# A change to a kernel

A Trainium2 kernel in raw Bass. Each change is traced through the code before it is run; then its result is given, and at the end why.

## The inputs

From the reference program:

~~~python
kernel_name = 'mk_dlrm_tower_d1_rec_r8_6a60c3'
~~~

The reference program's inputs, by name, type and shape:

~~~text
dense_ctx: float32 [512, 16]
ids: int32 [512, 39]
tbl_0: float32 [125000, 16]
tbl_1: float32 [1000, 16]
tbl_2: float32 [1000, 16]
tbl_3: float32 [1250, 16]
tbl_4: float32 [1250, 16]
tbl_5: float32 [1000, 16]
tbl_6: float32 [125000, 16]
tbl_7: float32 [125000, 16]
tbl_8: float32 [1250, 16]
tbl_9: float32 [1250, 16]
tbl_10: float32 [12500, 16]
tbl_11: float32 [1000, 16]
tbl_12: float32 [12500, 16]
tbl_13: float32 [125000, 16]
tbl_14: float32 [1250, 16]
tbl_15: float32 [1250, 16]
tbl_16: float32 [1000, 16]
tbl_17: float32 [1250, 16]
tbl_18: float32 [125000, 16]
tbl_19: float32 [1000, 16]
tbl_20: float32 [1000, 16]
tbl_21: float32 [1000, 16]
tbl_22: float32 [12500, 16]
tbl_23: float32 [1250, 16]
tbl_24: float32 [1250, 16]
tbl_25: float32 [1250, 16]
tbl_26: float32 [125000, 16]
tbl_27: float32 [1250, 16]
tbl_28: float32 [1000, 16]
tbl_29: float32 [125000, 16]
tbl_30: float32 [125000, 16]
tbl_31: float32 [12500, 16]
tbl_32: float32 [12500, 16]
tbl_33: float32 [1250, 16]
tbl_34: float32 [125000, 16]
tbl_35: float32 [1250, 16]
tbl_36: float32 [1000, 16]
tbl_37: float32 [1000, 16]
tbl_38: float32 [12500, 16]
W_top1: float32 [400, 512]
b_top1: float32 [512]
W_top2: float32 [512, 256]
b_top2: float32 [256]
W_top3: float32 [256, 1]
L0_rec_f0: float32 [1521, 128]
L0_rec_f1: float32 [4992, 128]
L0_rec_f2: float32 [4992, 128]
~~~

## The kernel

This version passes the check below.

~~~python
import numpy as np
import concourse.bass as bass
from concourse import mybir
from contextlib import ExitStack
B, F, D, M = 512, 39, 16, 128
P = 128
BLOCKS = B // P
TB = P // D
CHUNKS = 4
TILES = 4
CPOS = TILES * P
CB = TILES * TB
LO = 64
KX = LO + F
SH = 3
NT = 7
NSHIFT = (F + 1) // 2
PR = SH * F
FG = 4
NG = 10
ZF = TB * F
ZC = ZF + TB
PAD = 2 * TB
H1, H2 = 512, 256
DC = 16
def fields(g):
    return range(FG * g, min(FG * (g + 1), F))
ACT_GROUPS = [g for g in range(NG) if g % 2 == 0]
DVE_GROUPS = [g for g in range(NG) if g % 2 == 1]
NA, ND = len(ACT_GROUPS), len(DVE_GROUPS)
DVE_FIELDS = sum(len(fields(g)) for g in DVE_GROUPS)
SLOTS = TILES * NG
T_SLOT = {2: 0, 4: 1, 6: 2, 8: 3}
X0T_SLOT = 12
REP_SLOT = 13
ROLL_SLOT = {14 + 2 * t: t for t in range(NT)}
L0_SLOT = {19 + 2 * t: t for t in range(NT)}
X1_SLOT = 33
def program(nc, ids, tables, w0a, w0b, w1, w2, wt1, bt1, wt2, bt2, wt3, ctx_t, sel_d, selt_d, ident_d, mask_d, out):
    f32 = mybir.dt.float32
    f32r = mybir.dt.float32r
    i32 = mybir.dt.int32
    ALU = mybir.AluOpType
    ACT = mybir.ActivationFunctionType
    AX = mybir.AxisListType
    stack = ExitStack()
    with stack:
        def sb(name, shape, dt=f32):
            return stack.enter_context(nc.sbuf_tensor(name, shape, dt))
        def pb(name):
            return stack.enter_context(nc.psum_tensor(name, [P, 512], f32))
        def sem(name):
            return stack.enter_context(nc.semaphore(name))
        w1h = sb("w1h", [P, F, M], f32r)
        w1l = sb("w1l", [P, F, M], f32r)
        w2s = sb("w2s", [P, F, M])
        z_all = sb("z_all", [P, F, PAD + B])
        w1raw = z_all[:, :, :].rearrange("p f b -> p (f b)")[:, 0:F * M]
        w0braw = z_all[0:PR, :, :].rearrange("p f b -> p (f b)")[:, F * M:F * M + NT * M]
        selraw = z_all[0:KX, :, :].rearrange("p f b -> p (f b)")[:, 7000:7000 + (NT + 1) * PR]
        seltraw = z_all[0:KX, :, :].rearrange("p f b -> p (f b)")[:, 8000:8000 + F + 1]
        w0s = sb("w0s", [PR, NT, M])
        x1h = sb("x1h", [P, 2, CPOS], f32r)
        x1l = sb("x1l", [P, 2, CPOS], f32r)
        xs = sb("xs", [P, P, D], f32r)
        sel = sb("sel", [KX, NT + 1, PR], f32r)
        selt = sb("selt", [KX, F + 1], f32r)
        ident = sb("ident", [P, P])
        mask = sb("mask", [P, TB])
        bdiag = sb("bdiag", [P, TILES, ZC])
        x0t = sb("x0t", [P, 2, TILES, F + 1])
        cur1 = sb("cur1", [P, TILES, M])
        acc = sb("acc", [P, 2, M])
        fold = sb("fold", [P, 2, FG * M])
        psum_a = sb("psum_a", [P, 2, M])
        out0 = sb("out0", [P, B])
        out1 = sb("out1", [P, PAD + B])
        idx = sb("idx", [P, F], i32)
        b1c = sb("b1c", [P, H1 // P])
        b2c = sb("b2c", [P, H2 // P])
        w3c = sb("w3c", [P, H2 // P])
        ctx_sb = sb("ctx_sb", [DC, B])
        yrow = sb("yrow", [1, B])
        arena = sb("arena", [P, 22528 // 4])
        prod = arena[:, 0:2560].rearrange("p (s f m) -> p s f m", s=5, f=FG)
        rep = arena[0:PR, 2560:3072]
        z = arena[0:PR, 3072:4608].rearrange("p (s n) -> p s n", s=3)
        emb = arena[:, 4608:4608 + F * D].rearrange("p (f d) -> p f d", d=D)
        wt1_sb = arena[:, 0:2048].rearrange("p (k n) -> p k n", k=4)
        wt2_sb = arena[:, 2048:3072].rearrange("p (k n) -> p k n", k=4)
        h1 = arena[:, 3072:5120].rearrange("p (k n) -> p k n", k=4)
        out2 = arena[:, 5120:5632]
        h2 = fold
        ya = [pb("ya0"), pb("ya1")]
        yd = [pb("yd0"), pb("yd1")]
        roll = [pb("roll0"), pb("roll1")]
        c0 = pb("c0")
        misc = pb("misc")
        idx_in = sem("idx_in")
        const_in = sem("const_in")
        w1_in = sem("w1_in")
        late_in = sem("late_in")
        mlp_in = sem("mlp_in")
        emb_in = sem("emb_in")
        out_done = sem("out_done")
        pads_zero = sem("pads_zero")
        startup = sem("startup")
        sel_ready = sem("sel_ready")
        w0_ready = sem("w0_ready")
        w1h_ready = sem("w1h_ready")
        w1l_ready = sem("w1l_ready")
        emb_used = sem("emb_used")
        t_start = sem("t_start")
        misc_full = sem("misc_full")
        misc_free = sem("misc_free")
        xs_hi = sem("xs_hi")
        xs_ready = sem("xs_ready")
        x0t_ready = sem("x0t_ready")
        rep_full = sem("rep_full")
        rep_ready = sem("rep_ready")
        roll_full = sem("roll_full")
        z_ready = sem("z_ready")
        l0_done = sem("l0_done")
        x1_hi = sem("x1_hi")
        x1_ready = sem("x1_ready")
        ya_full = sem("ya_full")
        ya_free = sem("ya_free")
        yd_full = sem("yd_full")
        yd_free = sem("yd_free")
        prod_ready = sem("prod_ready")
        prod_free = sem("prod_free")
        acc_step = sem("acc_step")
        fold_step = sem("fold_step")
        asum_ready = sem("asum_ready")
        bdiag_ready = sem("bdiag_ready")
        cur1_ready = sem("cur1_ready")
        z_in = sem("z_in")
        o2_full = sem("o2_full")
        o2_ready = sem("o2_ready")
        h1_full = sem("h1_full")
        h1_ready = sem("h1_ready")
        h2_full = sem("h2_full")
        h2_ready = sem("h2_ready")
        y_full = sem("y_full")
        y_ready = sem("y_ready")
        block = stack.enter_context(nc.Block())
        def misc_base(bt, k):
            return bt * (5 * CHUNKS + 4) + 5 + 5 * k
        def misc_use(bt, k, what, n=0):
            extra = 4 if k == CHUNKS - 1 else 0
            at = {"t": 1 + n, "x0t": 2 + extra, "z": (0, 1 + extra, 3 + extra, 4 + extra)[n]}[what]
            return misc_base(bt, k) + at
        def z_use(bt, k, q, last):
            if last and k == CHUNKS - 1:
                return misc_base(bt, k) + q
            return misc_use(bt, k, "z", q)
        FLUSH = 5 + (BLOCKS - 1) * (5 * CHUNKS + 4) + 5 * (CHUNKS - 1) + TILES
        @block.sync
        def _(sp):
            sp.dma_start(idx[:], ids[0:P, :]).then_inc(idx_in, 16)
            sp.dma_start(selraw, sel_d).then_inc(const_in, 16)
            sp.dma_start(seltraw, selt_d).then_inc(const_in, 16)
            sp.dma_start(ident[:], ident_d).then_inc(const_in, 16)
            sp.dma_start(mask[:], mask_d).then_inc(const_in, 16)
            sp.dma_start(w0s[:].rearrange("p t m -> p (t m)"), w0a).then_inc(const_in, 16)
            sp.dma_start(w0braw, w0b).then_inc(const_in, 16)
            sp.dma_start(w1raw.rearrange("p (f m) -> p f m", m=M), w1.rearrange("(f g) m -> g f m", g=M)).then_inc(w1_in, 16)
            sp.dma_start(w2s[:], w2.rearrange("(f g) m -> g f m", g=M)).then_inc(late_in, 16)
            sp.dma_start(b1c[:], bt1).then_inc(late_in, 16)
            sp.dma_start(b2c[:], bt2).then_inc(late_in, 16)
            sp.dma_start(w3c[:], wt3).then_inc(late_in, 16)
            sp.dma_start(ctx_sb[:], ctx_t).then_inc(late_in, 16)
            with sp.Fori(0, BLOCKS - 1) as bt:
                sp.wait_ge(emb_in, bt * (16 * F) + 16 * F)
                sp.dma_start(idx[:], ids[bass.ds(bt * P + P, P), :]).then_inc(idx_in, 16)
            sp.wait_ge(cur1_ready, BLOCKS * 16 + 2)
            sp.wait_ge(x1_ready, BLOCKS * CHUNKS)
            sp.dma_start(wt1_sb[:, 0:3, :], wt1[0:3 * P, :].rearrange("(k p) n -> p k n", p=P)).then_inc(mlp_in, 16)
            sp.dma_start(wt1_sb[0:DC, 3, :], wt1[3 * P:3 * P + DC, :]).then_inc(mlp_in, 16)
            sp.dma_start(wt2_sb, wt2.rearrange("(k p) n -> p k n", p=P)).then_inc(mlp_in, 16)
            sp.wait_ge(y_ready, 1)
            sp.dma_start(out.rearrange("b o -> o b"), yrow[:]).then_inc(out_done, 16)
            sp.wait_ge(out_done, 16)
        @block.gpsimd
        def _(pool):
            def gather(f):
                nc.gpsimd.indirect_dma_start(emb[:, f, :], None, tables[f],
                                             bass.IndirectOffsetOnAxis(ap=idx[:, f:f + 1], axis=0)).then_inc(emb_in, 16)
            nc.gpsimd.memset(xs[32:LO, :, :].bitcast(f32), 0.0).then_inc(pads_zero, 1)
            pool.wait_ge(idx_in, 16)
            for f in range(F):
                gather(f)
            def tile_sum(tau, q, extra):
                s = q % 2
                steps = NA + 1
                for j in range(1, NA):
                    pool.wait_ge(prod_ready, tau * NA + j + 1)
                    if j == 1:
                        last = nc.gpsimd.tensor_tensor(fold[:, s, :], prod[:, 0, :, :].rearrange("p f m -> p (f m)"),
                                                       prod[:, 1, :, :].rearrange("p f m -> p (f m)"), ALU.add)
                        last.then_inc(fold_step, 1)
                    else:
                        pool.wait_ge(fold_step, tau * steps + j - 1)
                        last = nc.gpsimd.tensor_tensor(fold[:, s, :], fold[:, s, :],
                                                       prod[:, j, :, :].rearrange("p f m -> p (f m)"), ALU.add)
                        last.then_inc(fold_step, 1)
                    extra()
                pool.wait_ge(fold_step, tau * steps + NA - 1)
                pool.sem_inc(prod_free, NA)
                nc.gpsimd.tensor_tensor(fold[:, s, 0:2 * M], fold[:, s, 0:2 * M], fold[:, s, 2 * M:4 * M],
                                        ALU.add).then_inc(fold_step, 1)
                pool.wait_ge(fold_step, tau * steps + NA)
                pool.wait_ge(cur1_ready, tau + 1)
                nc.gpsimd.tensor_tensor(psum_a[:, s, :], fold[:, s, 0:M], fold[:, s, M:2 * M], ALU.add)\
                    .then_inc(asum_ready, 1)
                pool.sem_inc(fold_step, 1)
            def block_body(bt, last):
                queue = [] if last else list(range(F))
                every = 0
                def extra():
                    if queue:
                        gather(queue.pop(0))
                if not last:
                    pool.wait_ge(idx_in, bt * 16 + 32)
                    pool.wait_ge(emb_used, bt + 1)
                for t in range(CHUNKS * TILES):
                    tile_sum(bt * 16 + t, t % TILES, extra)
            with pool.Fori(0, BLOCKS - 1) as bt:
                block_body(bt, False)
            block_body(BLOCKS - 1, True)
        @block.scalar
        def _(act):
            act.sem_inc(ya_free, 2)
            act.sem_inc(misc_free, 1)
            act.wait_ge(const_in, 16 * 6)
            nc.scalar.activation(sel[:].rearrange("p t r -> p (t r)"), selraw, ACT.Copy).then_inc(sel_ready, 1)
            nc.scalar.activation(selt[:], seltraw, ACT.Copy).then_inc(sel_ready, 1)
            act.wait_ge(w1_in, 16)
            nc.scalar.activation(w1h[:].rearrange("p f m -> p (f m)"), w1raw, ACT.Copy).then_inc(w1h_ready, 1)
            def t_hi(n, use, j):
                act.wait_ge(misc_full, use + 1)
                act.wait_ge(pads_zero, 1)
                nc.scalar.activation(xs[0:F, :, 4 * j:4 * j + 4], misc[0:F, :].rearrange("p (d b) -> p b d", d=4), ACT.Copy)\
                    .then_inc(xs_hi, 1)
            def x0t_out(c, par, use, first=False):
                act.wait_ge(misc_full, use + 1)
                if not first:
                    act.wait_ge(yd_free, (c - 1) * (TILES * ND) + 2)
                nc.scalar.activation(x0t[:, par, :, :].rearrange("p q f -> p (q f)"), misc[:, 0:TILES * (F + 1)],
                                     ACT.Copy).then_inc(x0t_ready, 1)
                act.wait_ge(x0t_ready, c + 1)
                act.sem_inc(misc_free, 1)
            def rep_out(c):
                act.wait_ge(rep_full, c + 1)
                act.wait_ge(z_ready, c * NT)
                nc.scalar.activation(rep, roll[0][0:PR, :], ACT.Copy).then_inc(rep_ready, 1)
            def x1_hi_out(c, par):
                act.wait_ge(l0_done, c * NT + NT)
                nc.scalar.activation(x1h[:, par, :], c0[:], ACT.Copy).then_inc(x1_hi, 1)
            def z_out(col, use, cnt):
                act.wait_ge(misc_full, use + 1)
                nc.scalar.activation(z_all[:, :, bass.ds(col, TB)].rearrange("p f b -> p b f"),
                                     misc[:, 0:ZF].rearrange("p (b f) -> p b f", f=F), ACT.Copy).then_inc(z_in, 1)
                nc.scalar.activation(out1[:, bass.ds(col, TB)], misc[:, ZF:ZC], ACT.Copy).then_inc(z_in, 1)
                act.wait_ge(z_in, cnt)
                act.sem_inc(misc_free, 1)
            def products(tau, k, q, j):
                g = ACT_GROUPS[j]
                n = tau * NA + j
                bank = ya[(q * NA + j) % 2]
                act.wait_ge(ya_full, n + 1)
                act.wait_ge(prod_free, n + 1)
                for i, f in enumerate(fields(g)):
                    last = nc.scalar.activation(prod[:, j, i, :], bank[:, i * M:(i + 1) * M], ACT.Copy,
                                                scale=x0t[:, k % 2, q, f:f + 1])
                last.then_inc(prod_ready, 1)
                act.wait_ge(prod_ready, n + 1)
                act.sem_inc(ya_free, 1)
            for j in range(4):
                t_hi(j, j, j)
            x0t_out(0, 0, 4, first=True)
            rep_out(0)
            x1_hi_out(0, 0)
            def block_body(bt, last):
                for k in range(CHUNKS):
                    ahead = not (last and k == CHUNKS - 1)
                    c = bt * CHUNKS + k
                    par = (k + 1) % 2
                    for n in range(SLOTS):
                        q, g = divmod(n, NG)
                        tau = bt * 16 + (k * TILES + q)
                        if g == 1:
                            z_out(bt * P + (k * TILES + q) * TB, z_use(bt, k, q, last), tau * 2 + 2)
                        if ahead and k == CHUNKS - 1 and n - 1 in T_SLOT:
                            j = T_SLOT[n - 1]
                            t_hi(0, misc_use(bt, k, "t", j), j)
                        if ahead and n == X0T_SLOT + 1:
                            x0t_out(c + 1, par, misc_use(bt, k, "x0t"))
                        if ahead and n == REP_SLOT + 1:
                            rep_out(c + 1)
                        if ahead and n == X1_SLOT:
                            x1_hi_out(c + 1, par)
                        if g in ACT_GROUPS:
                            products(tau, k, q, ACT_GROUPS.index(g))
            with act.Fori(0, BLOCKS - 1) as bt:
                block_body(bt, False)
            block_body(BLOCKS - 1, True)
            for i in range(2):
                z_out(B + i * TB, FLUSH + i, 2 * (BLOCKS * 16 + 1 + i))
            act.wait_ge(late_in, 16 * 5)
            for i in range(H1 // P):
                act.wait_ge(h1_full, i + 1)
                nc.scalar.activation(h1[:, i, :], [ya[0], yd[0], ya[1], yd[1]][i][:], ACT.Relu, bias=b1c[:, i:i + 1])\
                    .then_inc(h1_ready, 1)
            for i in range(H2 // P):
                act.wait_ge(h2_full, i + 1)
                nc.scalar.activation(h2[:, i, :], roll[i][:], ACT.Relu, bias=b2c[:, i:i + 1]).then_inc(h2_ready, 1)
        @block.vector
        def _(dve):
            nc.vector.memset(cur1[:, 2:4, :], 0.0).then_inc(startup, 1)
            nc.vector.memset(acc[:, 1, :], 0.0).then_inc(startup, 1)
            nc.vector.memset(psum_a[:, 1, :], 0.0).then_inc(startup, 1)
            nc.vector.memset(bdiag[:, 2:4, :], 0.0).then_inc(startup, 1)
            dve.wait_ge(startup, 4)
            dve.sem_inc(cur1_ready, 1)
            dve.sem_inc(asum_ready, 1)
            dve.sem_inc(bdiag_ready, 2)
            dve.sem_inc(yd_free, 2)
            dve.sem_inc(prod_free, NA)
            dve.wait_ge(const_in, 16 * 6)
            for q in range(TILES):
                nc.vector.tensor_copy(bdiag[:, q, ZF:ZC], mask[:]).then_inc(startup, 1)
            nc.vector.tensor_tensor(w0s[:].rearrange("p t m -> p (t m)"), w0s[:].rearrange("p t m -> p (t m)"), w0braw,
                                    ALU.add).then_inc(w0_ready, 1)
            dve.wait_ge(w1h_ready, 1)
            nc.vector.tensor_tensor(w1l[:].rearrange("p f m -> p (f m)"), w1raw,
                                    w1h[:].rearrange("p f m -> p (f m)").bitcast(f32), ALU.subtract).then_inc(w1l_ready, 1)
            def t_lo(n, j):
                dve.wait_ge(xs_hi, n)
                nc.vector.tensor_tensor(xs[LO:KX, :, 4 * j:4 * j + 4], misc[0:F, :].rearrange("p (d b) -> p b d", d=4),
                                        xs[0:F, :, 4 * j:4 * j + 4].bitcast(f32), ALU.subtract).then_inc(xs_ready, 1)
                dve.wait_ge(xs_ready, n)
                dve.sem_inc(misc_free, 1)
            def pair_products(c, t):
                dve.wait_ge(rep_ready, c + 1)
                dve.wait_ge(roll_full, c * NT + t + 1)
                if t >= 3:
                    dve.wait_ge(l0_done, c * NT + t - 2)
                nc.vector.tensor_tensor(z[:, t % 3, :], roll[(t + 1) % 2][0:PR, :], rep, ALU.mult).then_inc(z_ready, 1)
            def x1_lo_out(c, par, sample):
                dve.wait_ge(x1_hi, c + 1)
                nc.vector.tensor_tensor(x1l[:, par, :], c0[:], x1h[:, par, :].bitcast(f32), ALU.subtract)
                nc.vector.tensor_reduce(out0[:, bass.ds(sample, CB)], c0[:].rearrange("p (b d) -> p b d", d=D),
                                        AX.X, ALU.add).then_inc(x1_ready, 1)
            def combine(tau, q):
                dve.wait_ge(asum_ready, tau + 2)
                nc.vector.tensor_tensor(cur1[:, q, :], acc[:, q % 2, :], psum_a[:, q % 2, :], ALU.add).then_inc(cur1_ready, 1)
            def make_bdiag(c, tau, k, q):
                dve.wait_ge(x0t_ready, c + 1)
                dve.wait_ge(misc_full, 0 + 1)
                xt = x0t[:, k % 2, q, 0:F].unsqueeze(1).broadcast_to([P, TB, F])
                mk = mask[:].unsqueeze(2).broadcast_to([P, TB, F])
                nc.vector.tensor_tensor(bdiag[:, q, 0:ZF].rearrange("p (b f) -> p b f", f=F), xt, mk, ALU.mult)\
                    .then_inc(bdiag_ready, 1)
            def accumulate(tau, k, q, j):
                g = DVE_GROUPS[j]
                n = tau * ND + j
                bank = yd[(q * ND + j) % 2]
                step = tau * DVE_FIELDS + (fields(g)[0] - FG * (j + 1))
                dve.wait_ge(yd_full, n + 1)
                for i, f in enumerate(fields(g)):
                    s = x0t[:, k % 2, q, f:f + 1]
                    y = bank[:, i * M:(i + 1) * M]
                    a = acc[:, q % 2, :]
                    if j == 0 and i == 0:
                        last = nc.vector.tensor_scalar(a, y, s, None, ALU.mult)
                    else:
                        dve.wait_ge(acc_step, step + i)
                        last = nc.vector.scalar_tensor_tensor(out=a, in0=y, scalar=s, in1=a, op0=ALU.mult, op1=ALU.add)
                    last.then_inc(acc_step, 1)
                dve.wait_ge(acc_step, step + len(fields(g)))
                dve.sem_inc(yd_free, 1)
            for j in range(4):
                t_lo(j + 1, j)
            for t in range(NT):
                pair_products(0, t)
            x1_lo_out(0, 0, 0)
            def block_body(bt, last):
                for k in range(CHUNKS):
                    ahead = not (last and k == CHUNKS - 1)
                    c = bt * CHUNKS + k
                    for n in range(SLOTS):
                        q, g = divmod(n, NG)
                        tau = bt * 16 + (k * TILES + q)
                        if g == 0:
                            dve.wait_ge(z_in, tau * 2)
                            make_bdiag(c, tau, k, q)
                        if g == 8:
                            combine(tau - 1, (q - 1) % TILES)
                        if ahead and k == CHUNKS - 1 and n - 1 in T_SLOT:
                            t_lo(bt * 4 + 4 + T_SLOT[n - 1] + 1, T_SLOT[n - 1])
                        if ahead and n - 2 in ROLL_SLOT:
                            pair_products(c + 1, ROLL_SLOT[n - 2])
                        if ahead and n == X1_SLOT + 1:
                            x1_lo_out(c + 1, (k + 1) % 2, bt * P + (k + 1) * CB)
                        if g in DVE_GROUPS:
                            accumulate(tau, k, q, DVE_GROUPS.index(g))
            with dve.Fori(0, BLOCKS - 1) as bt:
                block_body(bt, False)
            block_body(BLOCKS - 1, True)
            combine(BLOCKS * 16 - 1, 3)
            dve.wait_ge(o2_full, 1)
            nc.vector.tensor_copy(out2, c0[:]).then_inc(o2_ready, 1)
            dve.wait_ge(y_full, 1)
            nc.vector.tensor_copy(yrow[:], misc[0:1, :]).then_inc(y_ready, 1)
        @block.tensor
        def _(pe):
            mm = nc.tensor.matmul
            def transpose_embeddings(j, use):
                pe.wait_ge(misc_free, use + 1)
                pe.sem_inc(t_start, 1)
                for i in range(4):
                    d = 4 * j + i
                    last = nc.tensor.transpose(misc[0:F, i * P:(i + 1) * P], emb[:, :, d], ident[:])
                last.then_inc(misc_full, 1)
            def x0t_mm(bt1, k, use):
                pe.wait_ge(xs_ready, bt1 * 4 + 4)
                pe.wait_ge(misc_free, use + 1)
                xv = xs[0:KX, :, :].rearrange("p b d -> p (b d)")
                for q in range(TILES):
                    last = mm(misc[:, q * (F + 1):(q + 1) * (F + 1)], xv[:, k * CPOS + q * P:k * CPOS + (q + 1) * P],
                              selt[:], start=True, stop=True)
                last.then_inc(misc_full, 1)
            def select_mm(bank, s, k):
                xv = xs[0:KX, :, :].rearrange("p b d -> p (b d)")
                return mm(bank[0:PR, :], sel[:, s, :], xv[:, k * CPOS:(k + 1) * CPOS], start=True, stop=True)
            def rep_mm(c, k):
                pe.wait_ge(z_ready, c * NT)
                select_mm(roll[0], NT, k).then_inc(rep_full, 1)
            def roll_mm(c, t, k):
                if t == 1:
                    pe.wait_ge(rep_ready, c + 1)
                if t >= 2:
                    pe.wait_ge(z_ready, c * NT + t - 1)
                select_mm(roll[(t + 1) % 2], t, k).then_inc(roll_full, 1)
            def l0_mm(c, t):
                if t == 0:
                    pe.wait_ge(x1_ready, c)
                pe.wait_ge(z_ready, c * NT + t + 1)
                mm(c0[:], w0s[:, t, :], z[:, t % 3, :], start=(t == 0), stop=(t == NT - 1)).then_inc(l0_done, 1)
            def l1_mm(tau, k, q, g):
                f0, nf = fields(g)[0], len(fields(g))
                par = k % 2
                hi = x1h[:, par, q * P:(q + 1) * P]
                lo = x1l[:, par, q * P:(q + 1) * P]
                wh = w1h[:, f0:f0 + nf, :].rearrange("p f m -> p (f m)")
                wl = w1l[:, f0:f0 + nf, :].rearrange("p f m -> p (f m)")
                if g in ACT_GROUPS:
                    j = ACT_GROUPS.index(g)
                    bank, free, full, n = ya[(q * NA + j) % 2], ya_free, ya_full, tau * NA + j
                else:
                    j = DVE_GROUPS.index(g)
                    bank, free, full, n = yd[(q * ND + j) % 2], yd_free, yd_full, tau * ND + j
                pe.wait_ge(free, n + 1)
                o = bank[:, 0:nf * M]
                mm(o, hi, wh, start=True, stop=False)
                mm(o, hi, wl, start=False, stop=False)
                mm(o, lo, wh, start=False, stop=True).then_inc(full, 1)
            def z_mm(slot, q, use):
                pe.wait_ge(misc_free, use + 1)
                pe.wait_ge(bdiag_ready, slot + 1)
                pe.wait_ge(cur1_ready, slot + 1)
                mm(misc[:, 0:ZC], cur1[:, q, :], bdiag[:, q, :], start=True, stop=True).then_inc(misc_full, 1)
            pe.wait_ge(const_in, 16 * 6)
            pe.wait_ge(pads_zero, 1)
            pe.wait_ge(emb_in, 16 * F)
            for j in range(4):
                transpose_embeddings(j, j)
            pe.sem_inc(emb_used, 1)
            pe.wait_ge(sel_ready, 2)
            x0t_mm(0, 0, 4)
            rep_mm(0, 0)
            pe.wait_ge(w0_ready, 1)
            roll_mm(0, 0, 0)
            roll_mm(0, 1, 0)
            for t in range(NT):
                l0_mm(0, t)
                if t + 2 < NT:
                    roll_mm(0, t + 2, 0)
            pe.wait_ge(w1h_ready, 1)
            pe.wait_ge(w1l_ready, 1)
            pe.wait_ge(startup, 8)
            def block_body(bt, last):
                for k in range(CHUNKS):
                    ahead = not (last and k == CHUNKS - 1)
                    c = bt * CHUNKS + k
                    nk = (k + 1) % CHUNKS
                    nbt = bt + 1 if k == CHUNKS - 1 else bt
                    pe.wait_ge(x1_ready, c + 1)
                    for n in range(SLOTS):
                        q, g = divmod(n, NG)
                        tau = bt * 16 + (k * TILES + q)
                        if g == 0:
                            z_mm(tau, (q - 2) % TILES, z_use(bt, k, q, last))
                        if ahead and k == CHUNKS - 1 and n in T_SLOT:
                            if T_SLOT[n] == 0:
                                pe.wait_ge(emb_in, bt * (16 * F) + 32 * F)
                            transpose_embeddings(T_SLOT[n], misc_use(bt, k, "t", T_SLOT[n]))
                        if ahead and n == X0T_SLOT:
                            x0t_mm(nbt, nk, misc_use(bt, k, "x0t"))
                            if k == CHUNKS - 1:
                                pe.sem_inc(emb_used, 1)
                        if ahead and n == REP_SLOT:
                            rep_mm(c + 1, nk)
                        if ahead and n in ROLL_SLOT:
                            roll_mm(c + 1, ROLL_SLOT[n], nk)
                        if ahead and n in L0_SLOT:
                            l0_mm(c + 1, L0_SLOT[n])
                        l1_mm(tau, k, q, g)
            with pe.Fori(0, BLOCKS - 1) as bt:
                block_body(bt, False)
            block_body(BLOCKS - 1, True)
            for i in range(2):
                z_mm(BLOCKS * 16 + i, 2 + i, FLUSH + i)
            pe.wait_ge(late_in, 16 * 5)
            pe.wait_ge(z_in, 2 * (BLOCKS * 16 + 2))
            for f in range(F):
                last = mm(c0[:], w2s[:, f, :], z_all[:, f, PAD:], start=(f == 0), stop=(f == F - 1))
            last.then_inc(o2_full, 1)
            pe.wait_ge(mlp_in, 16 * 3)
            pe.wait_ge(yd_free, BLOCKS * 16 * ND + 2)
            pe.wait_ge(ya_free, BLOCKS * 16 * NA + 2)
            banks = [ya[0], yd[0], ya[1], yd[1]]
            for i in range(H1 // P):
                cols = slice(i * P, (i + 1) * P)
                mm(banks[i][:], wt1_sb[:, 0, cols], out0[:], start=True, stop=False)
                mm(banks[i][:], wt1_sb[:, 1, cols], out1[:, PAD:], start=False, stop=False)
                mm(banks[i][:], wt1_sb[0:DC, 3, cols], ctx_sb[:], start=False, stop=False)
            pe.wait_ge(o2_ready, 1)
            for i in range(H1 // P):
                cols = slice(i * P, (i + 1) * P)
                mm(banks[i][:], wt1_sb[:, 2, cols], out2, start=False, stop=True).then_inc(h1_full, 1)
            for kk in range(H1 // P):
                pe.wait_ge(h1_ready, kk + 1)
                for i in range(H2 // P):
                    last = mm(roll[i][:], wt2_sb[:, kk, i * P:(i + 1) * P], h1[:, kk, :], start=(kk == 0),
                              stop=(kk == H1 // P - 1))
                    if kk == H1 // P - 1:
                        last.then_inc(h2_full, 1)
            for kk in range(H2 // P):
                pe.wait_ge(h2_ready, kk + 1)
                last = mm(misc[0:1, :], w3c[:, kk:kk + 1], h2[:, kk, :], start=(kk == 0), stop=(kk == H2 // P - 1))
            last.then_inc(y_full, 1)
def pair_rows():
    f = np.arange(F)
    return [(f * F + (f + s) % F, ((f + s) % F) * F + f) for s in range(NSHIFT)]
def selections():
    s = np.zeros((KX, NT + 1, PR), np.float32)
    for t in range(NT + 1):
        for j in range(SH):
            shift = 0 if t == NT else SH * t + j
            if shift >= NSHIFT:
                continue
            for f in range(F):
                g = (f + shift) % F
                s[g, t, j * F + f] = s[LO + g, t, j * F + f] = 1.0
    return s
def kernel(**inputs):
    import concourse.bacc as _bacc
    from concourse.bass_utils import run_bass_kernel_spmd as _run
    a = {k: np.ascontiguousarray(v) for k, v in inputs.items()}
    w0 = a["L0_rec_f0"]
    w0a = np.zeros((PR, NT, M), w0.dtype)
    w0b = np.zeros((PR, NT, M), w0.dtype)
    for s, (ra, rb) in enumerate(pair_rows()):
        t, j = divmod(s, SH)
        w0a[j * F:(j + 1) * F, t] = w0[ra]
        if s:
            w0b[j * F:(j + 1) * F, t] = w0[rb]
    selt = np.zeros((KX, F + 1), np.float32)
    selt[np.arange(F), np.arange(F)] = selt[LO + np.arange(F), np.arange(F)] = 1.0
    mask = (np.arange(P)[:, None] // D == np.arange(TB)[None, :]).astype(np.float32)
    arrays = {"ids": a["ids"]}
    for f in range(F):
        arrays[f"tbl_{f}"] = a[f"tbl_{f}"]
    arrays.update(
        w0a=w0a.reshape(PR, NT * M), w0b=w0b.reshape(PR, NT * M), w1=a["L0_rec_f1"], w2=a["L0_rec_f2"],
        wt1=a["W_top1"], bt1=np.ascontiguousarray(a["b_top1"].reshape(-1, P).T),
        wt2=a["W_top2"], bt2=np.ascontiguousarray(a["b_top2"].reshape(-1, P).T),
        wt3=np.ascontiguousarray(a["W_top3"].reshape(-1, P).T), ctx_t=np.ascontiguousarray(a["dense_ctx"].T),
        sel=selections().reshape(KX, (NT + 1) * PR), selt=selt, ident=np.eye(P, dtype=np.float32), mask=mask)
    nc = _bacc.Bacc("TRN2", target_bir_lowering=False, num_devices=1)
    d = {k: nc.dram_tensor(f"in_{k}", v.shape, mybir.dt.from_np(v.dtype), kind="ExternalInput").ap()
         for k, v in arrays.items()}
    out = nc.dram_tensor("out_y", (B, 1), mybir.dt.float32, kind="ExternalOutput").ap()
    program(nc, d["ids"], [d[f"tbl_{f}"] for f in range(F)], d["w0a"], d["w0b"], d["w1"], d["w2"], d["wt1"], d["bt1"],
            d["wt2"], d["bt2"], d["wt3"], d["ctx_t"], d["sel"], d["selt"], d["ident"], d["mask"], out)
    r = _run(nc, [{f"in_{k}": v for k, v in arrays.items()}], core_ids=[0])
    return r.results[0]["out_y"]
~~~

## The check

Each version is built for the chip and then run in the instruction-level simulator with its race detector on. The run must end, and the outputs must be finite and agree with the reference within bounds. A version can fail by a data race, a semaphore race, a deadlock, NaN or inf, wrong values, a read of memory that it has not written, or a refusal by the build. The simulator fills memory that was never written with NaN and refuses most reads of bytes that still belong to an earlier tile.

## Change 1, to the kernel above

~~~diff
--- before.py
+++ after.py
@@ -29,6 +29,7 @@
 DVE_GROUPS = [g for g in range(NG) if g % 2 == 1]
 NA, ND = len(ACT_GROUPS), len(DVE_GROUPS)
 DVE_FIELDS = sum(len(fields(g)) for g in DVE_GROUPS)
+FOLDS = NA
 SLOTS = TILES * NG
 T_SLOT = {2: 0, 4: 1, 6: 2, 8: 3}
 X0T_SLOT = 12
@@ -70,9 +71,8 @@
         bdiag = sb("bdiag", [P, TILES, ZC])
         x0t = sb("x0t", [P, 2, TILES, F + 1])
         cur1 = sb("cur1", [P, TILES, M])
-        acc = sb("acc", [P, 2, M])
+        acc = sb("acc", [P, 2, 2, M])
         fold = sb("fold", [P, 2, FG * M])
-        psum_a = sb("psum_a", [P, 2, M])
         out0 = sb("out0", [P, B])
         out1 = sb("out1", [P, PAD + B])
         idx = sb("idx", [P, F], i32)
@@ -124,15 +124,12 @@
         x1_hi = sem("x1_hi")
         x1_ready = sem("x1_ready")
         ya_full = sem("ya_full")
-        ya_free = sem("ya_free")
         yd_full = sem("yd_full")
-        yd_free = sem("yd_free")
         prod_ready = sem("prod_ready")
-        prod_free = sem("prod_free")
         acc_step = sem("acc_step")
         fold_step = sem("fold_step")
-        asum_ready = sem("asum_ready")
         bdiag_ready = sem("bdiag_ready")
+        half_step = sem("half_step")
         cur1_ready = sem("cur1_ready")
         z_in = sem("z_in")
         o2_full = sem("o2_full")
@@ -192,28 +189,22 @@
                 gather(f)
             def tile_sum(tau, q, extra):
                 s = q % 2
-                steps = NA + 1
-                for j in range(1, NA):
-                    pool.wait_ge(prod_ready, tau * NA + j + 1)
-                    if j == 1:
-                        last = nc.gpsimd.tensor_tensor(fold[:, s, :], prod[:, 0, :, :].rearrange("p f m -> p (f m)"),
-                                                       prod[:, 1, :, :].rearrange("p f m -> p (f m)"), ALU.add)
-                        last.then_inc(fold_step, 1)
-                    else:
-                        pool.wait_ge(fold_step, tau * steps + j - 1)
-                        last = nc.gpsimd.tensor_tensor(fold[:, s, :], fold[:, s, :],
-                                                       prod[:, j, :, :].rearrange("p f m -> p (f m)"), ALU.add)
-                        last.then_inc(fold_step, 1)
+                total = fold[:, s, :]
+                base = (tau + 1) * FOLDS
+                def group(j):
+                    return prod[:, j, :, :].rearrange("p f m -> p (f m)")
+                pool.wait_ge(prod_ready, tau * NA + 4)
+                pool.wait_ge(cur1_ready, tau + 1)
+                nc.gpsimd.tensor_tensor(total, group(0), group(1), ALU.add).then_inc(fold_step, 1)
+                extra()
+                for j in range(2, NA):
+                    pool.wait_ge(prod_ready, tau * NA + j + 3)
+                    pool.wait_ge(fold_step, base + j - 1)
+                    nc.gpsimd.tensor_tensor(total, total, group(j), ALU.add).then_inc(fold_step, 1)
                     extra()
-                pool.wait_ge(fold_step, tau * steps + NA - 1)
-                pool.sem_inc(prod_free, NA)
+                pool.wait_ge(fold_step, base + NA - 1)
                 nc.gpsimd.tensor_tensor(fold[:, s, 0:2 * M], fold[:, s, 0:2 * M], fold[:, s, 2 * M:4 * M],
                                         ALU.add).then_inc(fold_step, 1)
-                pool.wait_ge(fold_step, tau * steps + NA)
-                pool.wait_ge(cur1_ready, tau + 1)
-                nc.gpsimd.tensor_tensor(psum_a[:, s, :], fold[:, s, 0:M], fold[:, s, M:2 * M], ALU.add)\
-                    .then_inc(asum_ready, 1)
-                pool.sem_inc(fold_step, 1)
             def block_body(bt, last):
                 queue = [] if last else list(range(F))
                 every = 0
@@ -230,8 +221,8 @@
             block_body(BLOCKS - 1, True)
         @block.scalar
         def _(act):
-            act.sem_inc(ya_free, 2)
             act.sem_inc(misc_free, 1)
+            act.sem_inc(prod_ready, 2)
             act.wait_ge(const_in, 16 * 6)
             nc.scalar.activation(sel[:].rearrange("p t r -> p (t r)"), selraw, ACT.Copy).then_inc(sel_ready, 1)
             nc.scalar.activation(selt[:], seltraw, ACT.Copy).then_inc(sel_ready, 1)
@@ -245,7 +236,7 @@
             def x0t_out(c, par, use, first=False):
                 act.wait_ge(misc_full, use + 1)
                 if not first:
-                    act.wait_ge(yd_free, (c - 1) * (TILES * ND) + 2)
+                    act.wait_ge(acc_step, c * (TILES * DVE_FIELDS) + (1 - TILES) * DVE_FIELDS)
                 nc.scalar.activation(x0t[:, par, :, :].rearrange("p q f -> p (q f)"), misc[:, 0:TILES * (F + 1)],
                                      ACT.Copy).then_inc(x0t_ready, 1)
                 act.wait_ge(x0t_ready, c + 1)
@@ -269,13 +260,11 @@
                 n = tau * NA + j
                 bank = ya[(q * NA + j) % 2]
                 act.wait_ge(ya_full, n + 1)
-                act.wait_ge(prod_free, n + 1)
+                act.wait_ge(fold_step, tau * FOLDS + max(j, 1))
                 for i, f in enumerate(fields(g)):
                     last = nc.scalar.activation(prod[:, j, i, :], bank[:, i * M:(i + 1) * M], ACT.Copy,
                                                 scale=x0t[:, k % 2, q, f:f + 1])
                 last.then_inc(prod_ready, 1)
-                act.wait_ge(prod_ready, n + 1)
-                act.sem_inc(ya_free, 1)
             for j in range(4):
                 t_hi(j, j, j)
             x0t_out(0, 0, 4, first=True)
@@ -318,15 +307,15 @@
         @block.vector
         def _(dve):
             nc.vector.memset(cur1[:, 2:4, :], 0.0).then_inc(startup, 1)
-            nc.vector.memset(acc[:, 1, :], 0.0).then_inc(startup, 1)
-            nc.vector.memset(psum_a[:, 1, :], 0.0).then_inc(startup, 1)
+            nc.vector.memset(acc[:, 1, :, :], 0.0).then_inc(startup, 1)
+            nc.vector.memset(fold[:, 1, 0:2 * M], 0.0).then_inc(startup, 1)
             nc.vector.memset(bdiag[:, 2:4, :], 0.0).then_inc(startup, 1)
             dve.wait_ge(startup, 4)
             dve.sem_inc(cur1_ready, 1)
-            dve.sem_inc(asum_ready, 1)
+            dve.sem_inc(fold_step, FOLDS)
+            dve.sem_inc(acc_step, DVE_FIELDS)
+            dve.sem_inc(half_step, 1)
             dve.sem_inc(bdiag_ready, 2)
-            dve.sem_inc(yd_free, 2)
-            dve.sem_inc(prod_free, NA)
             dve.wait_ge(const_in, 16 * 6)
             for q in range(TILES):
                 nc.vector.tensor_copy(bdiag[:, q, ZF:ZC], mask[:]).then_inc(startup, 1)
@@ -353,8 +342,13 @@
                 nc.vector.tensor_reduce(out0[:, bass.ds(sample, CB)], c0[:].rearrange("p (b d) -> p b d", d=D),
                                         AX.X, ALU.add).then_inc(x1_ready, 1)
             def combine(tau, q):
-                dve.wait_ge(asum_ready, tau + 2)
-                nc.vector.tensor_tensor(cur1[:, q, :], acc[:, q % 2, :], psum_a[:, q % 2, :], ALU.add).then_inc(cur1_ready, 1)
+                dve.wait_ge(fold_step, (tau + 2) * FOLDS)
+                dve.wait_ge(acc_step, (tau + 2) * DVE_FIELDS)
+                both = acc[:, q % 2, :, :]
+                nc.vector.tensor_tensor(both.rearrange("p c m -> p (c m)"), both.rearrange("p c m -> p (c m)"),
+                                        fold[:, q % 2, 0:2 * M], ALU.add).then_inc(half_step, 1)
+                dve.wait_ge(half_step, tau + 2)
+                nc.vector.tensor_tensor(cur1[:, q, :], both[:, 0, :], both[:, 1, :], ALU.add).then_inc(cur1_ready, 1)
             def make_bdiag(c, tau, k, q):
                 dve.wait_ge(x0t_ready, c + 1)
                 dve.wait_ge(misc_full, 0 + 1)
@@ -366,20 +360,18 @@
                 g = DVE_GROUPS[j]
                 n = tau * ND + j
                 bank = yd[(q * ND + j) % 2]
-                step = tau * DVE_FIELDS + (fields(g)[0] - FG * (j + 1))
+                step = (tau + 1) * DVE_FIELDS + (fields(g)[0] - FG * (j + 1))
                 dve.wait_ge(yd_full, n + 1)
                 for i, f in enumerate(fields(g)):
                     s = x0t[:, k % 2, q, f:f + 1]
                     y = bank[:, i * M:(i + 1) * M]
-                    a = acc[:, q % 2, :]
-                    if j == 0 and i == 0:
+                    a = acc[:, q % 2, i % 2, :]
+                    if j == 0 and i < 2:
                         last = nc.vector.tensor_scalar(a, y, s, None, ALU.mult)
                     else:
-                        dve.wait_ge(acc_step, step + i)
+                        dve.wait_ge(acc_step, step + i - 1)
                         last = nc.vector.scalar_tensor_tensor(out=a, in0=y, scalar=s, in1=a, op0=ALU.mult, op1=ALU.add)
                     last.then_inc(acc_step, 1)
-                dve.wait_ge(acc_step, step + len(fields(g)))
-                dve.sem_inc(yd_free, 1)
             for j in range(4):
                 t_lo(j + 1, j)
             for t in range(NT):
@@ -457,11 +449,13 @@
                 wl = w1l[:, f0:f0 + nf, :].rearrange("p f m -> p (f m)")
                 if g in ACT_GROUPS:
                     j = ACT_GROUPS.index(g)
-                    bank, free, full, n = ya[(q * NA + j) % 2], ya_free, ya_full, tau * NA + j
+                    bank, full, n = ya[(q * NA + j) % 2], ya_full, tau * NA + j
+                    pe.wait_ge(prod_ready, n + 1)
                 else:
                     j = DVE_GROUPS.index(g)
-                    bank, free, full, n = yd[(q * ND + j) % 2], yd_free, yd_full, tau * ND + j
-                pe.wait_ge(free, n + 1)
+                    bank, full, n = yd[(q * ND + j) % 2], yd_full, tau * ND + j
+                    done = sum(len(fields(x)) for x in DVE_GROUPS[:j - 1]) if j else -len(fields(DVE_GROUPS[-1]))
+                    pe.wait_ge(acc_step, (tau + 1) * DVE_FIELDS + done)
                 o = bank[:, 0:nf * M]
                 mm(o, hi, wh, start=True, stop=False)
                 mm(o, hi, wl, start=False, stop=False)
@@ -528,8 +522,8 @@
                 last = mm(c0[:], w2s[:, f, :], z_all[:, f, PAD:], start=(f == 0), stop=(f == F - 1))
             last.then_inc(o2_full, 1)
             pe.wait_ge(mlp_in, 16 * 3)
-            pe.wait_ge(yd_free, BLOCKS * 16 * ND + 2)
-            pe.wait_ge(ya_free, BLOCKS * 16 * NA + 2)
+            pe.wait_ge(acc_step, (BLOCKS * 16 + 1) * DVE_FIELDS)
+            pe.wait_ge(prod_ready, BLOCKS * 16 * NA + 2)
             banks = [ya[0], yd[0], ya[1], yd[1]]
             for i in range(H1 // P):
                 cols = slice(i * P, (i + 1) * P)
~~~

### Trace

1. The hunks in diff order.
   - `FOLDS = NA` is a new constant, 5.
   - `acc` becomes [P, 2, 2, M], and `psum_a` goes.
   - Semaphores `ya_free`, `yd_free`, `prod_free` and `asum_ready` go, and `half_step` comes.
   - `tile_sum` has new counts on `fold_step` and `prod_ready`, waits on `cur1_ready` ahead of its first add, and ends with 2*M columns of `fold`.
   - The Scalar seeds become `prod_ready` +2.
   - `x0t_out` waits on `acc_step`.
   - `products` waits on `fold_step` and drops its own wait.
   - The Vector seeds become `fold_step` 5, `acc_step` 19, `half_step` 1; the memsets change to `acc[:, 1, :, :]` and `fold[:, 1, 0:2 * M]`.
   - `combine` becomes two adds.
   - `accumulate` alternates two halves of `acc`.
   - `l1_mm` waits on `prod_ready` or `acc_step`, and the tail waits change likewise.

2. Pool counts. Per tile there are one add of groups 0 and 1, three for j=2..4, and the halving add: 5 = FOLDS. Tile tau starts at `base = (tau + 1) * FOLDS` because of the seed of 5. For tau=0 the waits are 6, 7, 8 before j=2, 3, 4, then 9 before the halving add; each requires exactly the previous add. `pool.wait_ge(prod_ready, tau * NA + 4)` is seed 2 plus two groups of the tile, and `tau * NA + j + 3` is seed plus j+1 groups. Could Pool's first increment precede the seed from Vector? Scalar's `act.wait_ge(fold_step, tau * FOLDS + max(j, 1))` needs 1 at tau=0, which only the seed supplies, and Pool waits on products behind it. Ordered.

3. Reuse of `prod`. Scalar at tile tau, group j overwrites what tile tau-1 read. That tile's base is tau*5; groups 0 and 1 are read by its first add (tau*5+1), group j by the add reaching tau*5+j. `max(j, 1)` is right for all five: at tau=1 the values are 6, 6, 7, 8, 9.

4. Reuse of `fold`. Pool tile tau writes `fold[:, tau % 2]`, read last by `combine(tau - 2)`. `cur1_ready` is 1 after the seed, 2 after `combine(-1)`, t+3 after `combine(t)`. Thus `pool.wait_ge(cur1_ready, tau + 1)` means `combine(tau - 2)` is done. At tau=1 the zeroed half is protected until `combine(-1)` has read it. This closes.

5. Bank reuse in `ya`. Product n uses bank n % 2, since tau and q share parity. `pe.wait_ge(prod_ready, n + 1)` with seed 2 means n-1 groups complete, so group n-2 is out. The removed `act.wait_ge(prod_ready, n + 1)` only preceded the `ya_free` increment; the increment now rides on the last activation, and the Trainium skill gives ScalarE a strict FIFO queue. Closes.

6. Bank reuse in `yd`. After tile tau `acc_step` is (tau+2)*19. For j=0, `done` is -3, so tile tau-1 has finished j=3, which is group n-2. For j=1 the sum is empty and tile tau-1 is complete. For j=4 it is 12, groups 0 to 2. At tau=0 the needs 16 and 19 are met by the seed. The tail asks 65*19 = 1235 and 322, both final totals. Closes.

7. `x0t_out` for chunk C waits for (4C-3)*19. The last tile of chunk C-2 is 4C-5, whose total is (4C-3)*19. At C=1 it is the seed, 19. Reads by `make_bdiag` are covered because `misc_full` from `x0t_mm` follows the earlier `z_mm` waits on `bdiag_ready`. Closes.

8. `accumulate`. For g=2j+1, `step` is (tau+1)*19 + 4j. Field i uses half i % 2, last written two fields before. The wait `step + i - 1` requires every field up to that one: at tau=0, j=1, i=0 it is 22, meaning three fields of j=0, including index 2, half 0. The groups before the last hold four fields each, so parity carries over. The first two fields overwrite with no wait of their own. Could they overtake `combine(tau - 2)`? `yd_full` for that group follows `z_mm` on the tensor queue, which waited `cur1_ready` for tau+1, hence that combine. Closes.

9. `combine`, first add. It reads `fold` after `fold_step` reaches (tau+2)*5, tile tau complete, and `acc` after `acc_step` reaches (tau+2)*19. For tau=-1 those are 5 and 19, the seeds, and the data is the memsets already awaited by `dve.wait_ge(startup, 4)`. Operands are SBUF and legal for Vector.

10. `combine`, second add. The first writes `both` in place with `.then_inc(half_step, 1)`, then `dve.wait_ge(half_step, tau + 2)`, then the second reads `both[:, 0, :]` and `both[:, 1, :]`. Does the wait require the first add? Values:
   - After `dve.sem_inc(half_step, 1)` the value is 1.
   - The first call is at tau=0, g=8: `combine(-1, 3)`. Its wait is for 1, already met by the seed. Its own add raises the value to 2.
   - `combine(0)` waits for 2, met by the previous combine's add; its own gives 3.
   - Middle, `combine(30)`: waits for 32, while before its add the value is already 32; its own gives 33.
   - Last, `combine(63, 3)`: waits for 65, already 65; its own gives 66.
   So the wait is one short in every call. The seed would fit numbering from tile 0, as with `fold_step`, where no `combine(-1)` adds to the count; here `combine(-1)` does add.

11. Does anything else order the pair? No other instruction lies between them, and `fold_step` and `acc_step` waits come before the first add. The adds are adjacent on Vector, and the second reads 256 columns that the first writes. The Trainium skill's VectorE page states that the drain does not make a same-engine read-after-write safe: with no semaphore between consecutive ops, stale elements were measured. In-order issue therefore does not close this. It is a read-after-write on `acc` with no effective ordering.

12. Remaining places. No deadlock: Pool's earlier `cur1_ready` wait needs `combine(tau - 2)`, issued at slot 8 of tile tau-1, which depends on Pool tile tau-2 and on tensor work up to group 7 of tile tau-1, none waiting for Pool tile tau. The calls of `extra()` stay four per tile, 64 per block for 39 gathers. `wt1_sb` overwrites `prod` only after `cur1_ready` 66, the last combine. `h2` over `fold` is also behind that combine. Space: `acc` gains and `psum_a` loses 1 KiB per partition, no growth.

13. Weighing. The counts for `fold`, `prod`, `ya`, `yd` and `x0t` close. The `half_step` wait is vacuous on every schedule, first at `combine(-1)`. `half_step` is raised and awaited only by Vector, so it is not a conflict between increments; the fault is unordered access to `acc`. Stale sums could follow as wrong values, but the race detector would meet the pair first. The forecast is a data race on `acc` between the two adds of `combine`.

Verdict before the run: it fails with a data race (chance of passing: 4 in 100).

### Result

The version failed with a data race.

~~~text
RaceCondition: Single-core race (core 0)
READ(acc) without proper synchronization with prior op WRITE(acc) which is DVE instruction #41, but this READ is only synchronized with DVE instructions through #38.
Prior Instruction I-3020 : DVE TensorTensor wait:S[acc_step]>=R[DVE_tmp_2949] out=[dt.float32@acc_set+256:[[512, 128], [1, 256]]] in=[dt.float32@acc_set+256:[[512, 128], [1, 256]], dt.float32@fold_set+512:[[1024, 128], [1, 256]]] op=AluOpType.add  update:S[half_step]++1
Current Instruction I-3022 : DVE TensorTensor wait:S[half_step]>=R[DVE_tmp_2947] out=[dt.float32@cur1_set+384:[[512, 128], [1, 128]]] in=[dt.float32@acc_set+256:[[512, 128], [1, 128]], dt.float32@acc_set+384:[[512, 128], [1, 128]]] op=AluOpType.add  update:S[cur1_ready]++1
~~~

## Trying a fix

Step 10 found this fault. I-3020 is the first add, raising `half_step`; I-3022 is the second, whose `half_step` wait leaves DVE synchronized only through #38, short of #41. The seed `dve.sem_inc(half_step, 1)` is the extra count, because `combine(-1)` already supplies one.

~~~diff
--- before.py
+++ after.py
@@ -315,5 +315,4 @@
             dve.sem_inc(fold_step, FOLDS)
             dve.sem_inc(acc_step, DVE_FIELDS)
-            dve.sem_inc(half_step, 1)
             dve.sem_inc(bdiag_ready, 2)
             dve.wait_ge(const_in, 16 * 6)
~~~

Without the seed, `combine(-1)` waits for 1 and its own first add supplies it; `combine(63)` waits for 65 and its add makes 65. Each wait is met by exactly the add before it, so no deadlock arises, and only Vector uses `half_step`. Space is unchanged. The remaining risk is a second race behind this one, in the new `acc_step`, `fold_step` or `prod_ready` counts; recounted, those close. Chance of passing: 91 in 100.

The patched version passed the check.

The run confirms that the missing order between the two adds was the only fault that the check met; it does not test the deletion on other inputs, and the patched version was not run on a chip. The patch cures the fault and adds no order beyond the awaited add. Both halves of `acc` and all of the change's other counts stay. Keeping the seed and waiting for `tau + 3` would be another place to mend.

## Why change 1 failed

The rule comes from the message and the Trainium skill's VectorE page: program order does not make a same-engine read-after-write safe, so a wait that is to order the two operations must be one that cannot be met before the producer has finished. Here that means that the count falls short without the producer's own increment. The original kernel had one add in `combine`, straight into `cur1`, and no intermediate to protect.

A chip may be exposed too: that page reports stale tails measured on trn2 between consecutive Vector operations without a semaphore. This kernel was not run there.

The trace in hindsight. Steps 10 and 11 decided it, and they hold. Step 10's sample counts recount correctly: `combine(30)` meets 32 from the seed and 31 earlier adds, and `combine(63, 3)` meets 65 from the seed and 64 earlier adds.

The other doubts, over `fold`, `prod`, `ya`, `yd` and `x0t`, are settled for the simulator by the patched version, which keeps all those counts and differs only in the `half_step` seed. The trace named no second fault, and the run showed none.

To carry over. When one Vector operation is split into a producer and a consumer with a new seeded semaphore, check at the first call that seed plus earlier increments falls short of the wait by exactly the producer's own increment. A call numbered tau = -1 that increments already supplies the offset.
